# A change to a kernel

A Trainium2 kernel in raw Bass. Each change is traced through the code before it is run; then its result is given, and at the end why.

## The inputs

From the reference program:

~~~python
kernel_name = 'mk_xattn_ffn_d2_seqx_r8_ec6e37'
~~~

The reference program's inputs, by name, type and shape:

~~~text
x: float32 [4, 512, 128]
ctx_1024: float32 [4, 154, 128]
mask_BxS2_if0: int32 [4, 154]
L0_xattn_Wk: float32 [128, 128]
L0_xattn_bk: float32 [128]
L0_xattn_Wv: float32 [128, 128]
L0_xattn_bv: float32 [128]
L0_xattn_Wq: float32 [128, 128]
L0_xattn_bq: float32 [128]
L0_xattn_Woff: float32 [80, 128]
L0_xattn_boff: float32 [80]
L0_xattn_Wo: float32 [128, 128]
L0_xattn_bo: float32 [128]
L0_ffn_gate_w: float32 [32, 128]
L0_ffn_w1: float32 [32, 128, 96]
L0_ffn_w3: float32 [32, 128, 96]
L0_ffn_w2: float32 [32, 96, 128]
L0_ffn_e_bias: float32 [32]
L1_xattn_Wq: float32 [16, 128, 8]
L1_xattn_bq: float32 [16, 8]
L1_xattn_Wk: float32 [16, 128, 8]
L1_xattn_bk: float32 [16, 8]
L1_xattn_Wv: float32 [16, 128, 8]
L1_xattn_bv: float32 [16, 8]
L1_xattn_gamma: float32 [128]
L1_xattn_beta: float32 [128]
L1_ffn_gate_W: float32 [8, 128]
L1_ffn_W_gate: float32 [8, 512, 128]
L1_ffn_W_up: float32 [8, 512, 128]
L1_ffn_W_down: float32 [8, 128, 512]
~~~

## The kernel

This version passes the check below. Parts that the changes do not touch are left out, as marked.

~~~python
import math
from collections import namedtuple
from contextlib import ExitStack
import concourse.bass as bass
from concourse import mybir
F32 = mybir.dt.float32
F32R = mybir.dt.float32r
BF16 = mybir.dt.bfloat16
I32 = mybir.dt.int32
U32 = mybir.dt.uint32
ALU = mybir.AluOpType
ACT = mybir.ActivationFunctionType
AX_X = mybir.AxisListType.X
P = 128
B, S, D = 4, 512, 128
M = 154
H, HD = 16, 8
NK = 5
QT = S // P
GH = 4
NG = H // GH
HK = H * NK
CW = 162
# ... lines 24 to 31 left out
class Steps:
    def __init__(self, eng, sem):
        self.eng, self.sem, self.n = eng, sem, 0
    def tick(self, ins):
        self.n += 1
        return ins.then_inc(self.sem, 1)
    def settle(self):
        if self.n:
            self.eng.wait_ge(self.sem, self.n)
    def link(self, ins):
        self.tick(ins)
        self.settle()
def seq_kernel(nc, a, out):
    ctx = ExitStack()
    with ctx:
        def sb(name, shape, dt=F32, where=ctx):
            return where.enter_context(nc.sbuf_tensor(name, shape, dt))
# ... lines 49 to 65 stand in the diff
        wo = sb("wo", [D, D])
        bkv = sb("bkv", [1, 2 * D])
# ... lines 68 to 74 left out
        bv1 = sb("bv1", [1, NG * P])
# ... lines 76 to 113 left out
        cpad = lsb("cpad", [D, CW])
        cprev = lsb("cprev", [D, CW])
        ctailp = lsb("ctailp", [D, P])
        ctail = lsb("ctail", [D, 2, P])
        mski = lsb("mski", [HK, M], I32)
        mskf = lsb("mskf", [HK, M])
        len3 = lsb("len3", [HK, 4])
        T1 = lsb("T1", [P, 3, 2, H * 32], BF16)
        T2 = lsb("T2", [P, 3, NG, P], BF16)
# ... lines 123 to 126 left out
        V1 = lsb("V1", [P, NG * P])
        att = lsb("att", [P, QT, D])
# ... lines 129 to 142 stand in the diff
        tabf, tabr = xnT, qT
        pk = asb("pk", [P, NK, 2, QT * GH, HD])
        vv0 = asb("vv0", [P, NK, 2, QT * GH, HD])
        pkr = asb("pkr", [P, NK, 2, QT * GH])
        sc = asb("sc", [P, NK, QT * GH])
        ee = asb("ee", [P, NK, QT * GH])
        coef = asb("coef", [P, 2, NK, 2, QT * GH])
        sm = asb("sm", [P, 3, QT * GH])
        ctok = asb("ctok", [P, QT, D])
        ctxT = yT
        vv = (vv0, vv1)
        a_ctx.close()
        c_ctx = ExitStack()
# ... lines 156 to 207 left out
        consts_in = sem("consts_in")
        late_consts_in = sem("late_consts_in")
        experts0_in = sem("experts0_in")
        setup_pool = sem("setup_pool")
        consts_made = sem("consts_made")
        experts0_split = sem("experts0_split")
# ... lines 214 to 220 stand in the diff
            s_a s_b s_c e_a e_b e_c ot_ps ot_ev ott_ps att_step att_normed gamma_step cost_read kept bias_added out_in
            act_step dve_step pool_step comb_step split_step arrived""".split()
        s = {n: sem(n) for n in names}
# ... lines 224 to 229 stand in the diff
        sk_dve = sem("sk_dve")
        sk_row_in = sem("sk_row_in")
        sk_row_exp = sem("sk_row_exp")
        sk_row_sum = sem("sk_row_sum")
        sk_row_ln = sem("sk_row_ln")
        sk_part_max = sem("sk_part_max")
        sk_turned = sem("sk_turned")
        sk_col_max = sem("sk_col_max")
        sk_col_spread = sem("sk_col_spread")
        sk_col_in = sem("sk_col_in")
        sk_col_exp = sem("sk_col_exp")
        sk_part_sum = sem("sk_part_sum")
        sk_col_sum = sem("sk_col_sum")
        sk_ones = sem("sk_ones")
        sk_log_in = sem("sk_log_in")
        sk_log_exp = sem("sk_log_exp")
        block = ctx.enter_context(nc.Block())
        INV_SQRT = 1.0 / math.sqrt(HD)
        def finish_turn(eng, name):
            eng.drain().then_inc(s["arrived"], 1)
            eng.wait_ge(go[name], 1)
            eng.sem_clear(go[name])
        @block.sync
        def _(sp):
            def load_batch(b):
                sp.dma_start(XI[:], a["x"][bass.ds(b, 1)].rearrange("a (t p) d -> p (a t) d", p=P)).then_inc(s["next_in"], 16)
                sp.dma_start(cpad[:], a["ctxp"][bass.ds(b, 1)].rearrange("a p m -> (a p) m")).then_inc(s["next_in"], 16)
# ... lines 257 to 266 stand in the diff
            late = [(ident3[:], a["ident3"]), (erow[:], a["erow"]), (lower[:], a["lower"]), (wo[:], a["wo"]),
                    (bo[:], a["bo"]), (wq1[:], a["wq1"]), (wk1[:], a["wk1"]), (wv1[:], a["wv1"]),
                    (bqk1[:], a["bqk1"]), (bv1[:], a["bv1"]), (gamma[:], a["gamma"]), (beta[:], a["beta"]),
                    (gw0[:], a["gw0"]), (eb0[:], a["eb0"]), (gw1[:], a["gw1"])]
            assert len(late) == N_LATE
            for dst, src in late:
                sp.dma_start(dst, src).then_inc(late_consts_in, 16)
            sp.dma_start(wg0r[:], a["wg0"]).then_inc(experts0_in, 16)
            sp.dma_start(wu0r[:], a["wu0"]).then_inc(experts0_in, 16)
            sp.dma_start(wd0[:], a["wd0"]).then_inc(experts0_in, 16)
            def next_turn():
                sp.wait_ge(s["arrived"], 4)
# ... lines 279 to 298 stand in the diff
            next_turn()
            def load_expert(e):
                w = e % WSLOTS
                cols = slice(e * F1D, (e + 1) * F1D)
                sp.dma_start(wg1r[:, w, :], a["wg1"][:, cols]).then_inc(expert_in[e], 16)
                sp.dma_start(wu1r[:, w, :], a["wu1"][:, cols]).then_inc(expert_in[e], 16)
                sp.dma_start(wd1[:, w], a["wd1"][:, e * (F1D // P):(e + 1) * (F1D // P)]).then_inc(expert_in[e], 16)
# ... lines 306 to 308 left out
            for e in range(WSLOTS, E1):
                sp.wait_ge(s["d_ps"], CHUNKS * B * (e - WSLOTS + 1))
                load_expert(e)
            for i, slot in enumerate(SLOTS):
                sp.wait_ge(s["x_sum"], i + 1)
                sp.dma_start(out[i:i + 1].rearrange("a (t p) d -> p (a t) d", p=P), XR[:, slot * QT:(slot + 1) * QT])\
                  .then_inc(s["out_in"], 16)
            sp.wait_ge(s["out_in"], 16 * B)
        @block.gpsimd
        def _(pool):
            zeros = [T2, V2d, NMp, att]
            for z in zeros:
                pool.memset(z[:], 0.0).then_inc(setup_pool, 1)
            pool.memset(Kbd[:].bitcast(F32), 0.0).then_inc(setup_pool, 1)
# ... lines 323 to 336 stand in the diff
                    pool.tensor_tensor(tabr[:], tabf[:], T1[:, 0, ch], ALU.subtract).then_inc(s["tab_split"], 1)
                    pool.wait_ge(s["tab_split"], i + 1)
                    c.link(pool.tensor_copy(T1[:, 1, ch], tabr[:]))
                    pool.tensor_tensor(T1[:, 2, ch], tabr[:], T1[:, 1, ch], ALU.subtract).then_inc(s["tab_ready"], 1)
                    pool.wait_ge(s["tab_ready"], i + 1)
            def tail_of_previous():
                pool.tensor_copy(ctailp[:].rearrange("p (j r) -> p j r", j=GH),
                                 cprev[:, P + 1:P + 33].unsqueeze(1).to_broadcast([D, GH, 32])).then_inc(s["tailp"], 1)
            def combine():
# ... lines 346 to 351 stand in the diff
                    pool.wait_ge(s["vw_ready"], g + 1)
                    part = vv[g % 2][:].rearrange("p k s q c -> p (k s) (q c)")
                    for n in (5, 2, 1):
                        c.link(pool.tensor_tensor(part[:, 0:n], part[:, 0:n], part[:, n:2 * n], ALU.add))
                        if n == 5:
                            c.link(pool.tensor_tensor(part[:, 0:1], part[:, 0:1], part[:, 4:5], ALU.add))
                    pool.tensor_copy(ctok[:, :, g * GH * HD:(g + 1) * GH * HD],
                                     part[:, 0].rearrange("p (t c) -> p t c", t=QT)).then_inc(s["ctok_pool"], 1)
                    pool.wait_ge(s["ctok_pool"], g + 1)
            def split_queries():
                c = Steps(pool, s["split_step"])
                for g in range(NG):
                    pool.wait_ge(s["q1_ev"], g + 1)
                    c.link(pool.tensor_scalar(qhi[:, g % 2, :], qhi[:, g % 2, :].bitcast(F32), pcol[:, 3:4], None, ALU.mult))
# ... lines 366 to 370 left out
            def keep(slot):
                pool.tensor_tensor(XR[:, bass.ds(slot * QT, QT), :], XX[:, QT:],
                                   beta[:].unsqueeze(1).to_broadcast([P, QT, D]), ALU.add).then_inc(s["kept"], 1)
            def add_attention(slot, n):
# ... lines 375 to 378 left out
                rows = bass.ds(slot * QT, QT)
                pool.tensor_tensor(XR[:, rows, :], XR[:, rows, :], att[:], ALU.add).then_inc(s["x3_ready"], 1)
# ... lines 381 to 394 left out
            def split_input(i):
                rows = slice(SLOTS[i] * S, (SLOTS[i] + 1) * S)
                pool.tensor_copy(xhall[:, rows], XT3[:, rows]).then_inc(x_split, 1)
                pool.wait_ge(x_split, 2 * i + 1)
                pool.tensor_tensor(xlall[:, rows], XT3[:, rows], xhall[:, rows].bitcast(F32), ALU.subtract).then_inc(x_split, 1)
# ... lines 400 to 405 stand in the diff
                pool.wait_ge(experts0_split, n + 1)
                pool.tensor_tensor(low[:], raw[:], high[:].bitcast(F32), ALU.subtract).then_inc(experts0_low, 1)
# ... lines 408 to 436 left out
            for n in range(N_TANH):
                pool.wait_ge(s["t_ready"], n + 1)
                pool.tensor_tensor(gS[:, n % 3, :], gS[:, n % 3, :], tS[:, n % 3, :], ALU.mult).then_inc(s["p_ready"], 1)
# ... lines 440 to 443 left out
        def act_ffn(act, chunks, between):
# ... lines 445 to 451 left out
            act.copy(yT[:], PS[:, 3, :]).then_inc(s["yT_ready"], 1)
        @block.scalar
        def _(act):
            def deviation(n, tiles=slice(0, 2 * QT)):
                act.wait_ge(s["ln_var"], n)
                act.activation(std[:, tiles], var[:, tiles], ACT.Sqrt).then_inc(s["ln_std"], 1)
            def turned(n, dst, bank):
                act.wait_ge(s["xnT_ps"], n)
                act.copy(dst[:], PS[:, bank, :]).then_inc(s["xnT_ready"], 1)
            def sampling(prev, slot):
                for n in range(NG * NK + 1):
                    if prev and n in DEVIATIONS:
# ... lines 464 to 482 stand in the diff
                        act.activation(ee[:], sc[:], ACT.Exp, scale=0.5 * INV_SQRT).then_inc(s["sc_exp"], 1)
                if prev:
                    keys()
                    turned(1, pnT, 4)
                    finished(slot, 2)
                    values(5)
                act.wait_ge(s["sc_in"], NG)
                act.activation(ee[:], sc[:], ACT.Exp, scale=0.5 * INV_SQRT).then_inc(s["sc_exp"], 1)
                if prev:
# ... lines 492 to 495 left out
                if prev:
                    queries(range(2, NG))
            def finished(slot, n):
                act.wait_ge(s["xnT_ps"], n)
                act.copy(XT3[:, bass.ds(slot * S, S)], PS[:, 0, :])
                act.copy(yT[:], PS[:, 0, :]).then_inc(s["xnT_ready"], 1)
            def keys():
                for g in range(NG):
                    act.wait_ge(s["k1_ps"], 2 * (g // 2) + 2)
                    src = PS[:, K_BANK[g], (g % 2) * 256:(g % 2) * 256 + M]
                    act.activation(ktmp[:, g, :], src, ACT.Identity, bias=bqk1[:, 1, g:g + 1])
                    act.activation(khi[:, g, :], src, ACT.Identity, bias=bqk1[:, 1, g:g + 1]).then_inc(s["k1_ev"], 1)
            def values(bank):
                act.wait_ge(s["v1_ps"], 1)
# ... lines 510 to 542 left out
            def batch(prev, more=True, slot=None):
                norms, turns = (4, 3) if prev else (1, 1)
                def between(j):
                    if j == 0:
                        act.wait_ge(s["cbT_ps"], 1)
                        act.copy(cbT[:], PS[0:96, 3, :].bitcast(BF16)[:, 0:S]).then_inc(s["cbT_ready"], 1)
# ... lines 549 to 556 left out
                act.copy(xhi[:], PS[:, 0, :]).then_inc(s["xhi_ready"], 1)
# ... lines 558 to 562 left out
            act.wait_ge(consts_in, 16 * N_CONSTS)
# ... lines 564 to 566 left out
            act.copy(wg0h[:], wg0r[:]).then_inc(experts0_split, 1)
            act.copy(wu0h[:], wu0r[:]).then_inc(experts0_split, 1)
            finish_turn(act, "act")
            act.wait_ge(late_consts_in, 16 * N_LATE)
# ... lines 571 to 591 left out
            def gate(n):
# ... lines 593 to 596 left out
                if n < N_TANH:
# ... lines 598 to 600 left out
                    act.copy(g, PS[:, 1 + n % 2, :]).then_inc(s["g_read"], 1)
# ... lines 602 to 633 left out
        def dve_ffn(dve, chunks, between):
            for j in range(chunks):
                dve.wait_ge(s["sg_ready"], j + 1)
                dve.wait_ge(s["gu_ps"], j + 1)
                dve.tensor_tensor(sg[:, j % 2, :], sg[:, j % 2, :], PS[:, 1, :], ALU.mult).then_inc(s["h_used"], 1)
# ... lines 639 to 641 left out
                dve.tensor_tensor(hh[:, j % 2, :], sg[:, j % 2, :], PS[:, 2, :], ALU.mult).then_inc(s["h_ready"], 1)
                between(j)
        @block.vector
# ... lines 645 to 650 stand in the diff
                c.link(last)
                for t in tiles:
                    last = dve.bn_aggr(mv[:, t, :], st[:, t, :])
                c.link(last)
                r = slice(tiles[0], tiles[-1] + 1)
                dve.tensor_scalar(var[:, r], mv[:, r, 1], EPS, None, ALU.add).then_inc(s["ln_var"], 1)
            def norm_apply(c, src, dst, tiles, n):
                r = slice(tiles[0], tiles[-1] + 1)
                dve.wait_ge(s["ln_std"], n)
                c.link(dve.reciprocal(rstd[:, r], std[:, r]))
                for t in tiles:
                    last = dve.tensor_scalar(dst[:, t, :], src[:, t, :], mv[:, t, 0:1], rstd[:, t:t + 1],
                                             ALU.subtract, ALU.mult)
                return last
            def prepare(c, j, ln):
# ... lines 666 to 681 left out
                if j == OFF_SLOT:
# ... lines 683 to 686 left out
                    c.link(dve.tensor_tensor(v0[:], v0[:], locrow[:], ALU.add))
                if j == OFF_SLOT + 1:
                    c.link(dve.tensor_scalar(vi[:], v0[:], rlength, None, ALU.mult))
                    c.link(dve.scalar_tensor_tensor(out=v0[:], in0=vi[:], scalar=minus_length, in1=v0[:], op0=ALU.mult, op1=ALU.add))
                if j == OFF_SLOT + 2:
                    c.link(dve.tensor_scalar(v1[:], v0[:], rlength, 0.0, ALU.mult, ALU.is_lt))
                    c.link(dve.scalar_tensor_tensor(out=v0[:], in0=v1[:], scalar=length, in1=v0[:], op0=ALU.mult, op1=ALU.add))
                if j == OFF_SLOT + 3:
                    c.link(dve.tensor_scalar(v0[:], v0[:], float(M) / (M - 1), -0.5, ALU.mult, ALU.add))
                    c.link(dve.tensor_copy(vi[:], v0[:]))
                if j == OFF_SLOT + 4:
# ... lines 698 to 704 stand in the diff
                        dve.wait_ge(s["tab_ps"], i + 1)
                        if i:
# ... lines 707 to 709 left out
                        dve.tensor_copy(t4[:, :, :, 0, :], ps[:, 0]).then_inc(s["tab_f"], 1)
                        dve.wait_ge(s["tab_f"], 2 * i + 1)
# ... lines 712 to 724 stand in the diff
                norm_apply(c, att, att, range(QT), n).then_inc(s["att_normed"], 1)
            def residual_stats(c, slot, n):
                dve.wait_ge(s["x3_ready"], n)
                norm_stats(c, XR[:, bass.ds(slot * QT, QT), :], range(QT))
            def residual_normed(c, slot, n):
                norm_apply(c, XR[:, bass.ds(slot * QT, QT), :], xn, range(QT), n).then_inc(s["xn_ready"], 1)
            def costs(c, slot, n):
                dve.wait_ge(s["cost_out"], n)
                dve.tensor_scalar(CST[:, bass.ds(slot * QT, QT), :], PS[:, 1, 0:QT * E1].rearrange("p (t e) -> p t e", t=QT),
                                  -20.0, None, ALU.mult).then_inc(s["cost_read"], 1)
            def sampling(c, prev, slot):
                if prev:
# ... lines 737 to 740 left out
                def weigh(g):
# ... lines 742 to 745 left out
                    dve.tensor_tensor(sc[:], sc[:], sm[:, 0, :].unsqueeze(1).to_broadcast([P, NK, QT * GH]),
                                      ALU.subtract).then_inc(s["sc_in"], 1)
                def weights(g):
                    dve.wait_ge(s["sc_exp"], g + 1)
# ... lines 750 to 752 left out
                    if g >= 2:
                        dve.wait_ge(s["vw_ready"], g - 1)
                    c.link(dve.tensor_tensor(w[:, :, 0, :], ee[:],
                                             sm[:, 2, :].unsqueeze(1).to_broadcast([P, NK, QT * GH]), ALU.mult))
                    dve.tensor_tensor(w[:, :, 1, :], w[:, :, 0, :], dxg[:, g], ALU.mult).then_inc(s["coef_ready"], 1)
# ... lines 758 to 763 stand in the diff
                    dve.reduce_sum(ctok[:, :, g * GH * HD:(g + 1) * GH * HD],
                                   vv[g % 2][:].rearrange("p k s (t j) c -> p t (j c) (k s)", t=QT), AX_X)\
# ... lines 766 to 782 stand in the diff
                        norm_stats(c, att, range(QT))
                    if n == 5 and prev:
                        attention_normed(c, 2)
                    if n == 9 and prev:
                        residual_stats(c, slot, 1)
                    if n == 12 and prev:
                        residual_normed(c, slot, 3)
                    if n >= 2:
                        m = n - 2
# ... lines 792 to 804 stand in the diff
                        if g == NG - 1 and k == NK - 2:
                            dve.wait_ge(s["pt_used"], m + 1)
                            c.link(products(slice(0, NK - 1)))
                weights(NG - 1)
                combine_last()
                if prev:
                    costs(c, slot, 1)
# ... lines 812 to 814 left out
                c.tick(dve.tensor_tensor(XX[:, 0:QT], XI[:], PS[:, 1, :].rearrange("p (t d) -> p t d", t=QT), ALU.add))
# ... lines 816 to 849 left out
            def attend(c, j, plan=PLAN):
                for n, (kind, g, t) in enumerate(MAX_UNITS):
                    if n // plan.max_per_slot - 1 != j:
                        continue
                    bank = plan.max_banks[n % 2]
                    dve.wait_ge(s["mx_ps"], n + 1)
                    if kind == "turn":
                        dve.tensor_tensor(qf[:, g, :], qf[:, g, :].bitcast(F32), PS[:, bank, :], ALU.add).then_inc(s["mx_used"], 1)
                        continue
                    src = PS[:, bank:bank + 2, :].rearrange("p a (j m) -> p (a j) m", j=2)[:, :, 0:M]
                    dve.reduce_max(nmx[:, t, :], src, AX_X).then_inc(s["mx_used"], 1)
                    if t == QT - 1:
# ... lines 862 to 865 left out
                        dve.scalar_tensor_tensor(out=nm[:, :, :, 25], in0=nmx[:], scalar=-1.0, in1=nmh[:].bitcast(F32),
                                                 op0=ALU.mult, op1=ALU.subtract).then_inc(s["nm_ready"], 1)
                        dve.wait_ge(s["nm_ready"], g + 1)
                g, part = (j - plan.s_slot) // 3, (j - plan.s_slot) % 3
                if j > plan.s_slot and part == 0 and g <= NG:
                    m = g - 1
                    dve.wait_ge(s["ott_ps"], m + 1)
                    pt = PS[:, 4, :].rearrange("p (t j c) -> p t j c", t=QT, j=GH)
# ... lines 874 to 910 left out
            dve.wait_ge(late_consts_in, 16 * N_LATE)
# ... lines 912 to 921 left out
            for g in range(NG):
                dve.wait_ge(s["q1_ev"], g + 1)
                dve.scalar_tensor_tensor(out=qf[:, g, :], in0=qhi[:, g % 2, :].bitcast(F32), scalar=pcol[:, 3:4],
                                         in1=qtmp[:, g, :], op0=ALU.mult, op1=ALU.add).then_inc(s["qf_ready"], 1)
# ... lines 926 to 971 left out
            def column_logs(it):
# ... lines 973 to 975 left out
                dve.tensor_scalar(y, total.bitcast(I32), LN_SLOPE, LN_OFFSET, ALU.mult, ALU.add).then_inc(sk_log_in, 1)
# ... lines 977 to 1017 left out
            def add_result(r):
                e, slot = UNITS[RESULTS[r]]
# ... lines 1020 to 1022 left out
                for t in range(QT):
                    row = slot * QT + t
# ... lines 1025 to 1030 left out
            for n in range(N_CHUNKS):
# ... lines 1032 to 1042 left out
                dve.tensor_tensor(hq[:, n % 4, :], g, PS[:, 3 + n % 3, :], ALU.mult).then_inc(s["h_ready"], 1)
# ... lines 1044 to 1053 left out
        def pe_ffn(pe, chunks, wgh, wgl, wuh, wul, wd, turn_weights, between):
            def down(j):
                pe.wait_ge(s["h_ready"], j + 1)
                pe.matmul(PS[:, 3, :], wd[:, j, :], hh[:, j % 2, :], start=(j == 0), stop=(j == chunks - 1),
                          skip_group_check=True).then_inc(s["d_ps"], 1)
            for j in range(chunks):
# ... lines 1060 to 1073 left out
                for i in range(GH):
                    e = (GH * j + i) // (I0 // 32)
                    last = pe.matmul(PS[32 * i:32 * i + 32, 2, :], ident3b[:, e:e + 1].to_broadcast([96, 32]),
# ... lines 1077 to 1085 left out
            for t in range(QT):
                last = pe.transpose(PS[:, 0, t * P:(t + 1) * P], yT[:, t * P:(t + 1) * P], ident[:])
            last.then_inc(s["yt_ps"], 1)
# ... lines 1089 to 1095 stand in the diff
                    last = pe.transpose(PS[:, bank, t * P:(t + 1) * P], xn[:, t0 + t, :], ident[:])
                last.then_inc(s["xnT_ps"], 1)
# ... lines 1098 to 1107 left out
            def prepare(j, norms, turns, prev):
# ... lines 1109 to 1123 left out
                if j == OFF_SLOT:
                    if prev:
                        pe.wait_ge(s["att_step"], 2)
                    pe.matmul(PS[0:HK, 4, :], woff[:], qT[:], start=True, stop=True).then_inc(s["off_ps"], 1)
                for i, ch in enumerate((1, 0)):
                    if j == TABLE_SLOTS[i]:
                        if i == 0:
                            pe.wait_ge(s["off_read"], 1)
                            pe.wait_ge(s["tails"], 2)
# ... lines 1133 to 1136 left out
                        for n in range(2):
                            rows = cpad[:, n:n + P] if ch == 0 else ctail[:, n, :]
                            there = vrow[:, n:n + P] if ch == 0 else vtail[:, n, :]
                            o = PS[:, 4, n * 2 * D:(n + 1) * 2 * D]
                            pe.matmul(o, rows, wkv[:], start=True, stop=False)
                            last = pe.matmul(o, there, bkv[:], start=False, stop=True)
                        last.then_inc(s["tab_ps"], 1)
                if j == DX_SLOT:
                    if prev:
                        pe.wait_ge(s["att_step"], 4)
                    pe.wait_ge(s["off_ready"], 1)
                    for t in range(QT):
# ... lines 1149 to 1214 stand in the diff
                    last = pe.transpose(PS[:, 0, t * P:(t + 1) * P], ctok[:, t, :], ident[:])
                last.then_inc(s["ctxT_ps"], 1)
# ... lines 1217 to 1230 left out
            def values(bank):
                pe.wait_ge(s["tailp"], 1)
# ... lines 1233 to 1239 stand in the diff
                    if g == 1 and values_first:
                        pe.wait_ge(s["v1_ready"], 1)
                    pe.matmul(PS[:, 4 + g, :], wq1[:, g * P:(g + 1) * P], pnT[:], start=True, stop=True).then_inc(s["q1_ps"], 1)
            def attend(j, plan=PLAN):
                for n, (kind, g, t) in enumerate(MAX_UNITS):
                    if n // plan.max_per_slot - 1 != j:
                        continue
                    bank = plan.max_banks[n % 2]
# ... lines 1248 to 1270 left out
                if j >= plan.s_slot and g < NG and part == 0:
                    if plan is TAIL_PLAN:
                        pe.wait_ge(s["mx_used"], MAX_UNITS.index(("turn", g, 0)) + 1)
# ... lines 1274 to 1294 left out
            def batch(prev, more=True):
# ... lines 1296 to 1310 left out
                sampling(prev)
# ... lines 1312 to 1316 left out
                if prev:
                    attend(-1)
                    pe.wait_ge(s["k1_ev"], NG)
                pe.wait_ge(s["score_in"], 1)
                pe.wait_ge(s["xlo_ready"], 1)
# ... lines 1322 to 1328 stand in the diff
                finish_turn(pe, "pe")
            for j in range(C0):
# ... lines 1331 to 1333 left out
            pe.wait_ge(late_consts_in, 16 * N_LATE)
# ... lines 1335 to 1352 left out
            def down(n):
# ... lines 1354 to 1357 left out
                pe.matmul(PS[:, 6 + u % 2, :], wd1[:, UNITS[u][0] % WSLOTS, i, :], hq[:, n % 4, :], start=(i == 0),
                          stop=(i == CHUNKS - 1), skip_group_check=True).then_inc(s["d_ps"], 1)
# ... lines 1360 to 1366 left out
            for n in range(N_CHUNKS):
                u, i = n // CHUNKS, n % CHUNKS
                e, slot = UNITS[u]
                cs, rows = slice(i * P, (i + 1) * P), slice(slot * S, (slot + 1) * S)
                if i == 0:
                    pe.wait_ge(expert_in[e], 48)
                    pe.wait_ge(experts1_split, 4 * e + 4)
                    pe.wait_ge(x_split, 2 * SLOTS.index(slot) + 2)
# ... lines 1375 to 1392 left out
                if i == 2 and u < SINK:
                    pe.wait_ge(sk_part_max, u + 1)
                    pe.transpose(PS[0:E1, 0, 0:P], scol[:, 0, :], ident[:]).then_inc(sk_turned, 1)
                if i == 3 and u < SINK:
                    pe.wait_ge(sk_col_max, u + 1)
                    pe.matmul(PS[:, 0, P:P + E1], smx[:].to_broadcast([E1, P]), ident[0:E1, 0:E1], start=True, stop=True)\
# ... lines 1399 to 1402 left out
            for n in range(N_CHUNKS - LAG, N_CHUNKS):
                down(n)
# ... lines 1405 to 1412 stand in the diff
NORM_SLOT, TURN_SLOT, Q_SLOT, QT_SLOT, OFF_SLOT, TABLE_SLOTS, DX_SLOT = 10, 12, 14, 15, 17, (18, 20), 23
DEVIATIONS = (1, 4, 11)
SLOTS = [1, 2, 3, 0]
# ... lines 1416 to 1422 left out
UNITS = [(e, slot) for e in range(WSLOTS) for slot in SLOTS] + [(e, slot) for slot in SLOTS for e in range(WSLOTS, E1)]
RESULTS, RESULTS_AT = [], []
_queue = [u for slot in SLOTS for u, unit in enumerate(UNITS) if unit[1] == slot]
# ... lines 1426 to 1442 left out
_OUTS = [((B, S, D), "float32")]
def _layout(x, ctx_1024, mask_BxS2_if0, **w):
    import numpy as np
    f = np.float32
    def padded(m, slots, tail=()):
        fill = np.zeros(m.shape[:-1] + (32 - slots * HD,), f)
        fill[..., :len(tail)] = tail
        return np.concatenate([m] * slots + [fill], -1).reshape(m.shape[:-2] + (H * 32,))
    a = {}
    p = np.arange(P)
    a["ident"] = np.eye(P, dtype=f)
    a["ident3"] = np.tile(np.eye(32, dtype=f), (3, 1))
# ... lines 1455 to 1465 stand in the diff
    a["onerow"] = np.ones((1, P), f)
# ... lines 1467 to 1483 stand in the diff
    a["wk1"] = padded(t(w["L1_xattn_Wk"]), 3)
    a["wv1"] = padded(t(w["L1_xattn_Wv"]), 1)
    bq = padded(w["L1_xattn_bq"], 3).reshape(NG, P).T
    bk = padded(w["L1_xattn_bk"], 3, (1, 1)).reshape(NG, P).T
    a["bqk1"] = np.stack([bq, bk], 1)
    a["bv1"] = padded(w["L1_xattn_bv"], 1, (1,))[None]
    a["gamma"] = np.tile(w["L1_xattn_gamma"][None], (P, 1))
    a["beta"] = np.tile(w["L1_xattn_beta"][None], (P, 1))
    a["gw0"] = w["L0_ffn_gate_w"].T
    a["eb0"] = np.tile(w["L0_ffn_e_bias"][None], (P, 1))
    a["gw1"] = w["L1_ffn_gate_W"].T
    a["wg0"] = w["L0_ffn_w1"].transpose(1, 0, 2).reshape(D, -1)
    a["wu0"] = w["L0_ffn_w3"].transpose(1, 0, 2).reshape(D, -1)
# ... lines 1497 to 1518 left out
~~~

## The check

Each version is built for the chip and then run in the instruction-level simulator with its race detector on. The run must end, and the outputs must be finite and agree with the reference within bounds. A version can fail by a data race, a semaphore race, a deadlock, NaN or inf, wrong values, a read of memory that it has not written, or a refusal by the build. The simulator fills memory that was never written with NaN and refuses most reads of bytes that still belong to an earlier tile. The race detector takes semaphore waits and drains, with what follows from them, as order. Queue order serves between TensorE's matmuls and transposes, except in the row-tile case below; on another engine it does not order a compute instruction's write after an earlier compute instruction's read, whatever the distance. It also counts as data races, when nothing orders them, two engines on one PSUM bank and 32-partition quadrant, reads included; two matmuls from different row tiles of one tiling mode into one bank and quadrant; and two Pool instructions in which different Q7 cores both read or both write the same 16 partitions, the cores being counted from each operand's start partition. A wait on an engine's compute instruction covers its earlier compute instructions. Most reads of SBUF or PSUM bytes last written under another tensor's name are refused, padding included.

## Change 1, to the kernel above

~~~diff
--- before.py
+++ after.py
@@ -49,17 +49,21 @@
         def sem(name):
             return ctx.enter_context(nc.semaphore(name))
         PS = ctx.enter_context(nc.psum_tensor("PS", [P, 8, 512], F32))
+        index = nc.dram_tensor("index", [HK, S], BF16).ap()
         ident = sb("ident", [P, P])
         identb = sb("identb", [P, P], BF16)
         ident3 = sb("ident3", [3 * 32, 32])
         ident3b = sb("ident3b", [3 * 32, 32], BF16)
         pcol = sb("pcol", [P, 8])
+        jmask = sb("jmask", [P, GH])
+        jmaskb = sb("jmaskb", [P, GH], BF16)
         locrow = sb("locrow", [HK, S])
         erow = sb("erow", [P, 32])
         lower = sb("lower", [P, E1 * E1])
         onerow = sb("onerow", [1, P])
         vrow = sb("vrow", [1, CW])
         vtail = sb("vtail", [1, 2, P])
+        vtailp = sb("vtailp", [1, P])
         wkv = sb("wkv", [D, 2 * D])
         wq0 = sb("wq0", [D, D])
         woff = sb("woff", [D, HK])
@@ -129,14 +133,13 @@
         a_ctx = ExitStack()
         asb = lambda name, shape, dt=F32: sb(name, shape, dt, a_ctx)
         qT = asb("qT", [D, S])
-        v0 = asb("v0", [HK, S])
-        v1 = asb("v1", [HK, S])
-        vi = asb("vi", [HK, S], I32)
         dxf = asb("dxf", [HK, S])
         ibf = asb("ibf", [HK, S], BF16)
-        cbc = asb("cbc", [P, GH, S], BF16)
-        oh1 = asb("oh1", [P, 2, GH, S], BF16)
-        oh2 = asb("oh2", [P, 2, S], BF16)
+        with ExitStack() as off_ctx:
+            v0 = sb("v0", [HK, S], F32, off_ctx)
+            v1 = sb("v1", [HK, S], F32, off_ctx)
+            vi = sb("vi", [HK, S], I32, off_ctx)
+        oh = asb("oh", [P, SLOTS_OH, GH + 1, S], BF16)
         gs = asb("gs", [P, 2, S])
         qhg = asb("qhg", [P, NG, QT, GH * HD])
         dxg = asb("dxg", [P, NG, NK, QT * GH])
@@ -214,7 +217,7 @@
         experts0_low = sem("experts0_low")
         names = """next_in prev_in residual_made prev_used tails tailp tab_ps tab_f tab_split tab_ready ln_var ln_std xn_ready xnT_ps xnT_ready
             q_ps qT_ready qhg_ready off_ps off_read off_ready dxT_ps dxg_ready
-            bc_a bc_b bc_c ev_a ev_b oh_a oh_b oh_c g_ps g_ev pt_ps pt_used sc_in sc_exp coef_ready vw_ready ctok_pool ctok_ready
+            index_ready oh_in0 oh_in1 oh_in2 oh_in3 oh_main oh_tail vv_used g_ps g_ev pt_ps pt_used sc_in sc_exp coef_ready vw_ready ctok_pool ctok_ready
             ctxT_ps ctxT_ready y_ps xhi_ready xlo_ready lg_ps score_in cb3_ready cbT_ps cbT_ready
             gu_ps g_in sg_ready h_used h_ready d_ps g_read t_ready p_ready up_ps y_stored y_added acc_ps yT_ready yt_ps x_sum
             q1_ps q1_ev k1_ps k1_ev v1_ps v1_ready kbd_ready qf_ready mx_ps mx_used nm_ready qn_ready cost_out x3_ready
@@ -224,6 +227,7 @@
         turn_sems = range(s[names[0]].num, s[names[-1]].num + 1)
         assert [s[n].num for n in names] == list(turn_sems)
         go = {e: sem("go_" + e) for e in ("pe", "act", "dve", "pool")}
+        index_out = sem("index_out")
         expert_in = [sem("expert%d_in" % e) for e in range(E1)]
         experts1_split = sem("experts1_split")
         x_split = sem("x_split")
@@ -257,10 +261,26 @@
                 sp.dma_start(mski[:], a["mask"][bass.ds(b, 1)].rearrange("a p m -> (a p) m")).then_inc(s["next_in"], 16)
             def load_previous(b):
                 sp.dma_start(cprev[:], a["ctxp"][bass.ds(b, 1)].rearrange("a p m -> (a p) m")).then_inc(s["prev_in"], 16)
+            def store_index():
+                sp.wait_ge(s["index_ready"], 1)
+                sp.dma_start(index[:], ibf[:]).then_inc(index_out, 16)
+                sp.wait_ge(index_out, 16)
+                sp.sem_clear(index_out)
+            def spread_index():
+                for n in range(NG * NK):
+                    if n >= SLOTS_OH:
+                        sp.wait_ge(s["g_ps"], n - SLOTS_OH + 1)
+                    rows = index[GH * n:GH * n + GH]
+                    landed = s["oh_in%d" % (n % SLOTS_OH)]
+                    sp.dma_start(oh[:, n % SLOTS_OH, 0:GH, :], rows.unsqueeze(0).to_broadcast([P, GH, S]))\
+                      .then_inc(landed, 16)
+                    sp.dma_start(oh[:, n % SLOTS_OH, GH, :], rows.unsqueeze(0).to_broadcast([P // GH, GH, S]))\
+                      .then_inc(landed, 16)
             load_batch(0)
             consts = [(ident[:], a["ident"]), (wq0[:], a["wq0"]), (bq0[:], a["bq0"]), (bcol[:], a["bcol"]),
-                      (onerow[:], a["onerow"]), (woff[:], a["woff"]), (pcol[:], a["pcol"]), (locrow[:], a["locrow"]),
-                      (wkv[:], a["wkv"]), (bkv[:], a["bkv"]), (vrow[:], a["vrow"]), (vtail[:], a["vtail"])]
+                      (onerow[:], a["onerow"]), (woff[:], a["woff"]), (pcol[:], a["pcol"]), (jmask[:], a["jmask"]), (locrow[:], a["locrow"]),
+                      (wkv[:], a["wkv"]), (bkv[:], a["bkv"]), (vrow[:], a["vrow"]), (vtail[:], a["vtail"]),
+                      (vtailp[:], a["vtailp"])]
             assert len(consts) == N_CONSTS
             for dst, src in consts:
                 sp.dma_start(dst, src).then_inc(consts_in, 16)
@@ -279,20 +299,26 @@
                 sp.sem_clear(turn_sems)
                 for e in go:
                     sp.sem_inc(go[e], 1)
+            store_index()
             next_turn()
             for b in (0,):
+                spread_index()
                 sp.wait_ge(s["residual_made"], 1)
                 load_batch(b + 1)
                 load_previous(b)
                 sp.wait_ge(s["prev_in"], 16)
+                store_index()
                 next_turn()
             with sp.Fori(1, B - 1) as b:
+                spread_index()
                 sp.wait_ge(s["residual_made"], 1)
                 load_batch(b + 1)
                 sp.wait_ge(s["prev_used"], 1)
                 load_previous(b)
                 sp.wait_ge(s["prev_in"], 16)
+                store_index()
                 next_turn()
+            spread_index()
             sp.wait_ge(s["prev_used"], 1)
             load_previous(B - 1)
             sp.wait_ge(s["prev_in"], 16)
@@ -323,14 +349,14 @@
             pool.memset(Kb2[:].bitcast(F32), 0.0).then_inc(setup_pool, 1)
             pool.memset(XR[:, 0:QT, :], 0.0).then_inc(setup_pool, 1)
             pool.wait_ge(consts_in, 16 * N_CONSTS)
-            pool.tensor_copy(identb[:], ident[:]).then_inc(consts_made, 1)
+            pool.tensor_copy(jmaskb[:], jmask[:]).then_inc(consts_made, 1)
             pool.wait_ge(setup_pool, 7)
             def prepare():
                 c = Steps(pool, s["pool_step"])
                 pool.wait_ge(s["next_in"], 48)
                 for n in range(2):
-                    src = cpad[:, P + n:P + n + 32].unsqueeze(1).to_broadcast([D, GH, 32])
-                    pool.tensor_copy(ctail[:, n, :].rearrange("p (j r) -> p j r", j=GH), src).then_inc(s["tails"], 1)
+                    src = cpad[:, P + n:P + n + 32].unsqueeze(2).to_broadcast([D, 32, GH])
+                    pool.tensor_copy(ctail[:, n, :].rearrange("p (r j) -> p r j", j=GH), src).then_inc(s["tails"], 1)
                 for i, ch in enumerate((1, 0)):
                     pool.wait_ge(s["tab_f"], 2 * i + 2)
                     c.link(pool.tensor_copy(T1[:, 0, ch], tabf[:]))
@@ -346,6 +372,7 @@
                 c = Steps(pool, s["comb_step"])
                 for g in range(NG - 1):
                     pool.wait_ge(s["coef_ready"], g + 1)
+                    pool.wait_ge(s["vv_used"], NK * (g + 1))
                     w = coef[:, g % 2].rearrange("p k s q -> p (k s q)").unsqueeze(2).to_broadcast([P, NK * 2 * QT * GH, HD])
                     v = vv[g % 2][:].rearrange("p k s q c -> p (k s q) c")
                     pool.tensor_tensor(v, v, w, ALU.mult).then_inc(s["vw_ready"], 1)
@@ -400,6 +427,7 @@
             prepare()
             finish_turn(pool, "pool")
             pool.wait_ge(late_consts_in, 16 * N_LATE)
+            pool.tensor_copy(identb[:], ident[:]).then_inc(consts_made, 1)
             pool.tensor_copy(ident3b[:], ident3[:]).then_inc(consts_made, 1)
             add_bias()
             for n, (high, low, raw) in enumerate(((wg0h, wg0l, wg0r), (wu0h, wu0l, wu0r))):
@@ -464,19 +492,18 @@
                         i = DEVIATIONS.index(n)
                         deviation(i + 1, slice(QT, 2 * QT) if i == 0 else slice(0, QT))
                     if n < NG * NK:
-                        act.wait_ge(s["bc_a"], n + 1)
-                        if n >= 1:
-                            act.wait_ge(s["oh_a"], n)
-                        act.copy(cbc[:, 0:2, :], PS[:, 0:2, :]).then_inc(s["ev_a"], 1)
-                        act.wait_ge(s["bc_b"], n + 1)
-                        if n >= 1:
-                            act.wait_ge(s["oh_b"], n)
-                        act.copy(cbc[:, 2:4, :], PS[:, 2:4, :]).then_inc(s["ev_b"], 1)
+                        act.wait_ge(s["g_ps"], n + 1)
+                        if n >= 2:
+                            act.wait_ge(s["pt_ps"], n - 1)
+                        act.copy(gs[:, n % 2, :], PS[:, 5 + n % 2, :]).then_inc(s["g_ev"], 1)
                     if n >= 1:
-                        act.wait_ge(s["g_ps"], n)
-                        if n >= 3:
-                            act.wait_ge(s["pt_ps"], n - 2)
-                        act.copy(gs[:, (n - 1) % 2, :], PS[:, 5 + (n - 1) % 2, :]).then_inc(s["g_ev"], 1)
+                        m = n - 1
+                        g, k = m // NK, m % NK
+                        if k == 0 and g >= 2:
+                            act.wait_ge(s["ctok_pool"], g - 1)
+                        act.wait_ge(s["pt_ps"], m + 1)
+                        pt = PS[:, PT_BANK[m % 2], :].rearrange("p (q v s c) -> p v s q c", q=QT * GH, v=2, s=2)
+                        act.copy(vv[g % 2][:, k], pt[:, 1]).then_inc(s["vv_used"], 1)
                     if n > NK and n % NK == 2:
                         g = n // NK - 1
                         act.wait_ge(s["sc_in"], g + 1)
@@ -645,6 +672,7 @@
         def _(dve):
             dve.wait_ge(consts_in, 16 * N_CONSTS)
             dve.wait_ge(setup_pool, 7)
+            dve.wait_ge(consts_made, 1)
             def norm_stats(c, src, tiles):
                 for t in tiles:
                     last = dve.bn_stats(st[:, t, :], src[:, t, :])
@@ -698,7 +726,7 @@
                     c.link(dve.tensor_tensor(dxf[:], vi[:], v0[:], ALU.is_gt))
                     c.link(dve.tensor_tensor(v1[:], vi[:], dxf[:], ALU.subtract))
                 if j == OFF_SLOT + 5:
-                    c.tick(dve.tensor_scalar(ibf[:], v1[:], 1.0, None, ALU.add))
+                    dve.tensor_scalar(ibf[:], v1[:], 1.0, None, ALU.add).then_inc(s["index_ready"], 1)
                     dve.tensor_tensor(dxf[:], v0[:], v1[:], ALU.subtract).then_inc(s["off_ready"], 1)
                 for i in range(2):
                     if j == TABLE_SLOTS[i]:
@@ -712,13 +740,13 @@
                         dve.tensor_tensor(t4[:, :, :, 1, :], ps[:, 1], t4[:, :, :, 0, :], ALU.subtract).then_inc(s["tab_f"], 1)
                 if j == DX_SLOT:
                     dve.wait_ge(s["tab_ready"], 1)
-                    for h in range(GH):
-                        r = slice(32 * h, 32 * h + 32)
-                        for p in range(3):
-                            c.tick(dve.tensor_copy(T2[r, p, :, r], T1[r, p, 1, :].rearrange("p (g h c) -> p g h c", g=NG, h=GH)[:, :, h, :]))
+                    for p in range(3):
+                        c.tick(dve.tensor_tensor(T2[:, p].rearrange("p g (h c) -> p g h c", h=GH),
+                                                 T1[:, p, 1, :].rearrange("p (g h c) -> p g h c", g=NG, h=GH),
+                                                 jmaskb[:].unsqueeze(1).unsqueeze(3).to_broadcast([P, NG, GH, 32]), ALU.mult))
                     dve.wait_ge(s["dxT_ps"], 1)
                     for g in range(NG):
-                        src = PS[:, 4, 0:QT * HK].rearrange("p (t h k) -> p k t h", t=QT, k=NK)[:, :, :, g * GH:(g + 1) * GH]
+                        src = PS[:, 4, 0:QT * HK].rearrange("p (t g k h) -> p g k t h", t=QT, g=NG, k=NK)[:, g]
                         last = dve.tensor_copy(dxg[:, g].rearrange("p k (t h) -> p k t h", t=QT), src)
                     last.then_inc(s["dxg_ready"], 1)
             def attention_normed(c, n):
@@ -758,6 +786,7 @@
                 def combine_last():
                     g = NG - 1
                     dve.wait_ge(s["coef_ready"], NG)
+                    dve.wait_ge(s["vv_used"], NG * NK)
                     w = coef[:, g % 2].rearrange("p k s q -> p (k s q)").unsqueeze(2).to_broadcast([P, NK * 2 * QT * GH, HD])
                     v = vv[g % 2][:].rearrange("p k s q c -> p (k s q) c")
                     c.link(dve.tensor_tensor(v, v, w, ALU.mult))
@@ -766,17 +795,10 @@
                        .then_inc(s["ctok_ready"], 1)
                 for n in range(NG * NK + 2):
                     if n < NG * NK:
-                        dve.wait_ge(s["ev_a"], n + 1)
-                        if n >= 2:
-                            dve.wait_ge(s["g_ps"], n - 1)
-                        dve.tensor_scalar(oh1[:, n % 2, 0:2, :], cbc[:, 0:2, :], pcol[:, 0:1], None, ALU.is_equal)\
-                           .then_inc(s["oh_a"], 1)
-                        dve.wait_ge(s["bc_c"], n + 1)
-                        dve.tensor_scalar(oh2[:, n % 2, :], PS[:, 4, :], pcol[:, 1:2], None, ALU.is_equal)\
-                           .then_inc(s["oh_c"], 1)
-                        dve.wait_ge(s["ev_b"], n + 1)
-                        dve.tensor_scalar(oh1[:, n % 2, 2:4, :], cbc[:, 2:4, :], pcol[:, 0:1], None, ALU.is_equal)\
-                           .then_inc(s["oh_b"], 1)
+                        dve.wait_ge(s["oh_in%d" % (n % SLOTS_OH)], 32 * (n // SLOTS_OH + 1))
+                        tail, main = oh[:, n % SLOTS_OH, GH, :], oh[:, n % SLOTS_OH, 0:GH, :]
+                        dve.tensor_scalar(tail, tail, pcol[:, 1:2], None, ALU.is_equal).then_inc(s["oh_tail"], 1)
+                        dve.tensor_scalar(main, main, pcol[:, 0:1], None, ALU.is_equal).then_inc(s["oh_main"], 1)
                     if n == 1 and prev:
                         norm_apply(c, XX, xn, range(QT, 2 * QT), 1).then_inc(s["xn_ready"], 1)
                     if n == 2 and prev:
@@ -792,13 +814,11 @@
                         g, k = m // NK, m % NK
                         if k == 0 and g >= 1:
                             weights(g - 1)
-                            if g >= 2:
-                                dve.wait_ge(s["ctok_pool"], g - 1)
                         dve.wait_ge(s["pt_ps"], m + 1)
-                        pt = PS[:, 7, :].rearrange("p (q v s c) -> p v s q c", q=QT * GH, v=2, s=2)
+                        pt = PS[:, PT_BANK[m % 2], :].rearrange("p (q v s c) -> p v s q c", q=QT * GH, v=2, s=2)
                         q = qhg[:, g].rearrange("p t (j c) -> p (t j) c", j=GH)
-                        dve.tensor_tensor(pk[:, k], pt[:, 0], q.unsqueeze(1).to_broadcast([P, 2, QT * GH, HD]), ALU.mult)
-                        dve.tensor_copy(vv[g % 2][:, k], pt[:, 1]).then_inc(s["pt_used"], 1)
+                        dve.tensor_tensor(pk[:, k], pt[:, 0], q.unsqueeze(1).to_broadcast([P, 2, QT * GH, HD]), ALU.mult)\
+                           .then_inc(s["pt_used"], 1)
                         if k == NK - 1:
                             dve.wait_ge(s["pt_used"], m + 1)
                             weigh(g)
@@ -1089,7 +1109,6 @@
         @block.tensor
         def _(pe):
             pe.wait_ge(consts_in, 16 * N_CONSTS)
-            pe.wait_ge(consts_made, 1)
             def turn(norms, t0, bank):
                 pe.wait_ge(s["xn_ready"], norms)
                 for t in range(QT):
@@ -1149,66 +1168,45 @@
                         last = pe.transpose(PS[:, 4, t * HK:(t + 1) * HK], dxf[:, t * P:(t + 1) * P], ident[0:HK, 0:HK])
                     last.then_inc(s["dxT_ps"], 1)
             def sampling(prev):
-                for n in range(NG * NK + 2):
-                    if n == NG * NK + 1 and prev:
-                        pe.wait_ge(s["ev_b"], NG * NK)
+                for n in range(NG * NK + 1):
+                    if n == NG * NK and prev:
                         keys()
-                        pe.wait_ge(s["oh_c"], NG * NK)
                         turn(1, QT, 4)
                         turn(2, 0, 0)
                     if n < NG * NK:
-                        g, k = n // NK, n % NK
-                        row = lambda j: (GH * g + j) * NK + k
-                        if n >= 1:
-                            pe.wait_ge(s["ev_a"], n)
-                        for j in range(2):
-                            last = pe.matmul(PS[:, j, :], identb[0:HK, row(j):row(j) + 1].to_broadcast([HK, P]), ibf[:],
-                                             start=True, stop=True)
-                        last.then_inc(s["bc_a"], 1)
-                        if n >= 1:
-                            pe.wait_ge(s["ev_b"], n)
-                        for j in range(2, 4):
-                            last = pe.matmul(PS[:, j, :], identb[0:HK, row(j):row(j) + 1].to_broadcast([HK, P]), ibf[:],
-                                             start=True, stop=True)
-                        last.then_inc(s["bc_b"], 1)
-                        if n >= 1:
-                            pe.wait_ge(s["oh_c"], n)
-                        for j in range(4):
-                            last = pe.matmul(PS[32 * j:32 * j + 32, 4, :],
-                                             identb[0:HK, row(j):row(j) + 1].to_broadcast([HK, 32]), ibf[:],
-                                             start=True, stop=True)
-                        last.then_inc(s["bc_c"], 1)
-                    if 1 <= n <= NG * NK:
-                        m = n - 1
-                        g = m // NK
-                        o = PS[:, 5 + m % 2, :]
-                        if m >= 2:
-                            pe.wait_ge(s["g_ev"], m - 1)
-                        pe.wait_ge(s["oh_c"], m + 1)
+                        g, slot = n // NK, n % SLOTS_OH
+                        o = PS[:, 5 + n % 2, :]
+                        if n >= 2:
+                            pe.wait_ge(s["g_ev"], n - 1)
+                        pe.wait_ge(s["oh_tail"], n + 1)
                         for p in range(3):
-                            pe.matmul(o, T2[:, p, g, :], oh2[:, m % 2, :], start=(p == 0), stop=False, skip_group_check=True)
-                        pe.wait_ge(s["oh_a"], m + 1)
-                        pe.wait_ge(s["oh_b"], m + 1)
+                            pe.matmul(o, T2[:, p, g, :], oh[:, slot, GH, :], start=(p == 0), stop=False, skip_group_check=True)
+                        pe.wait_ge(s["oh_main"], n + 1)
                         for p in range(3):
                             for j in range(GH):
                                 h = GH * g + j
-                                last = pe.matmul(o[32 * j:32 * j + 32, :], T1[:, p, 0, 32 * h:32 * h + 32], oh1[:, m % 2, j, :],
+                                last = pe.matmul(o[32 * j:32 * j + 32, :], T1[:, p, 0, 32 * h:32 * h + 32], oh[:, slot, j, :],
                                                  start=False, stop=(p == 2), skip_group_check=True)
                         last.then_inc(s["g_ps"], 1)
-                    if n >= 2:
-                        m = n - 2
+                    if n >= 1:
+                        m = n - 1
                         pe.wait_ge(s["g_ev"], m + 1)
-                        if m >= 1:
-                            pe.wait_ge(s["pt_used"], m)
+                        if m >= 2:
+                            pe.wait_ge(s["pt_used"], m - 1)
+                            pe.wait_ge(s["vv_used"], m - 1)
                         for t in range(QT):
-                            last = pe.transpose(PS[:, 7, t * P:(t + 1) * P], gs[:, m % 2, t * P:(t + 1) * P], ident[:])
+                            last = pe.transpose(PS[:, PT_BANK[m % 2], t * P:(t + 1) * P], gs[:, m % 2, t * P:(t + 1) * P], ident[:])
                         last.then_inc(s["pt_ps"], 1)
                 if prev:
                     values(5)
                     pe.wait_ge(s["pt_used"], NG * NK)
+                    pe.wait_ge(s["vv_used"], NG * NK)
                     queries(True)
                     logits(2)
                     pe.wait_ge(s["cost_read"], 1)
+                else:
+                    pe.wait_ge(s["pt_used"], NG * NK)
+                    pe.wait_ge(s["vv_used"], NG * NK)
                 pe.wait_ge(s["ctok_pool"], NG - 1)
                 pe.wait_ge(s["ctok_ready"], 1)
                 for t in range(QT):
@@ -1233,7 +1231,7 @@
                 pe.matmul(PS[:, bank, :], cprev[:, 1:1 + P], wv1[:], start=True, stop=False)
                 pe.matmul(PS[:, bank, :], vrow[:, 1:1 + P], bv1[:], start=False, stop=True)
                 pe.matmul(PS[:, bank + 1, :], ctailp[:], wv1[:], start=True, stop=False)
-                pe.matmul(PS[:, bank + 1, :], vtail[:, 1, :], bv1[:], start=False, stop=True).then_inc(s["v1_ps"], 1)
+                pe.matmul(PS[:, bank + 1, :], vtailp[:], bv1[:], start=False, stop=True).then_inc(s["v1_ps"], 1)
             def queries(values_first):
                 pe.wait_ge(s["xnT_ready"], 1)
                 for g in range(NG):
@@ -1322,7 +1320,7 @@
                 if prev:
                     pe.sem_inc(s["prev_used"], 1)
                 else:
-                    pe.wait_ge(consts_made, 2)
+                    pe.wait_ge(consts_made, 3)
                     pe.wait_ge(experts0_low, 2)
                     pe.wait_ge(experts0_in, 48)
                 pe_ffn(pe, C0, wg0h, wg0l, wu0h, wu0l, wd0, turn_weights, between)
@@ -1405,8 +1403,10 @@
             for r, when in enumerate(RESULTS_AT):
                 if when == N_CHUNKS:
                     turn_result(r)
-N_CONSTS, N_LATE = 12, 15
+N_CONSTS, N_LATE = 14, 15
+SLOTS_OH = 4
 K_BANK = [3, 3, 2, 2]
+PT_BANK = (7, 1)
 Plan = namedtuple("Plan", "max_per_slot max_banks s_slot s_bank")
 PLAN = Plan(2, (4, 6), 10, 6)
 TAIL_PLAN = Plan(2, (2, 6), 3, 0)
@@ -1455,11 +1455,12 @@
     slot = (p % 32) // HD
     pc = np.zeros((P, 8), f)
     pc[:, 0] = p
-    pc[:, 1] = P + p % 32
-    pc[:, 2] = p % NK - (NK + 1) // 2
+    pc[:, 1] = P + p // GH
+    pc[:, 2] = p // GH % NK - (NK + 1) // 2
     pc[:, 3] = -(slot == 1).astype(f)
     pc[:, 4] = -(slot == 2).astype(f)
     a["pcol"] = pc
+    a["jmask"] = (p[:, None] % GH == np.arange(GH)).astype(f)
     a["locrow"] = np.tile(np.arange(S, dtype=f), (HK, 1))
     a["erow"] = np.tile(np.arange(32, dtype=f), (P, 1))
     a["lower"] = np.tile(np.tril(np.ones((E1, E1), f), -1).reshape(1, -1), (P, 1))
@@ -1467,17 +1468,19 @@
     v = np.zeros((1, CW), f)
     v[:, 1:1 + M] = 1
     a["vrow"] = v
-    a["vtail"] = np.stack([np.tile(v[:, P + n:P + n + 32], (1, GH)) for n in range(2)], 1)
+    a["vtail"] = np.stack([np.repeat(v[:, P + n:P + n + 32], GH, 1) for n in range(2)], 1)
+    a["vtailp"] = np.tile(v[:, P + 1:P + 33], (1, GH))
     a["wkv"] = np.concatenate([w["L0_xattn_Wk"].T, w["L0_xattn_Wv"].T], 1)
     a["wq0"] = w["L0_xattn_Wq"].T
-    a["woff"] = w["L0_xattn_Woff"].T
+    by_step = np.arange(HK).reshape(NG, GH, NK).transpose(0, 2, 1).reshape(-1)
+    a["woff"] = w["L0_xattn_Woff"].T[:, by_step]
     a["wo"] = w["L0_xattn_Wo"].T
     a["bkv"] = np.concatenate([w["L0_xattn_bk"], w["L0_xattn_bv"]])[None]
     a["bq0"] = w["L0_xattn_bq"][None]
     a["bo"] = np.tile(w["L0_xattn_bo"][None], (P, 1))
     bc = np.zeros((P, 2), f)
     bc[:, 0] = w["L0_xattn_bq"]
-    bc[:HK, 1] = w["L0_xattn_boff"]
+    bc[:HK, 1] = w["L0_xattn_boff"][by_step]
     a["bcol"] = bc
     t = lambda m: m.transpose(1, 0, 2)
     a["wq1"] = padded(t(w["L1_xattn_Wq"]), 3)
~~~

### Trace

1. The diff, in order.
- Allocations: DRAM `index` [80, 512] BF16; new `jmask`, `jmaskb`, `vtailp`; `v0`, `v1`, `vi` go into a closed inner context; `oh` [P, 4, 5, 512] BF16 replaces `cbc`, `oh1`, `oh2`.
- Semaphores: `index_ready`, `oh_in0..3`, `oh_main`, `oh_tail`, `vv_used` in the turn set; `index_out` outside it.
- SP: `store_index`, `spread_index`, and their calls around the turns.
- Pool: `jmaskb` made early, `identb` late; `ctail` is now (r j); `combine` waits on `vv_used`.
- ACT sampling: `gs` evacuation one trip earlier, and `vv` copied from `PT_BANK[m % 2]`.
- DVE: waits on `consts_made`, T2 by mask, `dxg` view, in-place one-hots, and `pk` only from the PT bank.
- PE: no index broadcast; transposes alternate banks 7 and 1; end waits; `vtailp`; `consts_made` 3.
- Layout: `N_CONSTS` 14, `pcol` columns 1 and 2, `jmask`, `vtail`, `vtailp`, `by_step`.

2. Space. Old: `v0`+`v1`+`vi` = 6144 bytes, `cbc` 4096, `oh1` 8192, `oh2` 2048, together 20480. New `oh`: 4*5*1024 = 20480, laid over the freed 6144. The arena does not grow; the constants add 512+16+8 bytes. Small.

3. Are the shared bytes of `v0`/`v1`/`vi` and `oh` safe? The `oh` DMAs of a turn are issued after `next_turn()`, which waits for `arrived` 4 and so follows `prepare`. In the other direction, `v0` is written in the next `prepare` on DVE, after DVE waited `pt_ps` 20, which follows every read of `oh` by PE. Each slot is fully rewritten by two DMAs before `dve.tensor_scalar(tail, tail, ...)` reads it: columns 0:GH by one and GH by the other. Closed by `oh_in`.

4. Slot counts. n=0: `oh_in0` gets 16+16, and DVE waits 32*(0+1). n=4: SP waits `g_ps` 1, so PE has finished slot 0 and DVE's wait at 32 has passed; then 64. n=19: slot 3, 32*5 = 160, SP having waited `g_ps` 16. Both DMAs of a slot are needed for the total, so the shared semaphore cannot pass early. `index_out` is waited at 16 and cleared by the same engine with nothing in flight. A later `store_index` waits `index_ready`, which DVE raises after it has waited for all 20 spreads. Closed.

5. Index meaning. `by_step` puts original column (4g+h)*5+k at (5g+k)*4+h, and SP reads rows 4n..4n+3 with n=5g+k. The `dxg` view "(t g k h)" agrees, as does `pcol[:, 2]` with p//4%5. For the tail, source [32, 4, 512] into 128 partitions gives partition p row p%4; `pcol[:, 1]` = 128+p//4, `ctail` (r j) and `jmask` p%4 agree. The two sides have different dims but equal counts (65536 elements each). The Trainium skill reports DMAs with the two sides' dims split differently, though it does not say what the builder checks. This stays a small doubt for the build.

6. Constants. The list counts 14: eight through `jmask`, then `locrow`, `wkv`, `bkv`, `vrow`, `vtail`, `vtailp`. `jmaskb` is `consts_made` 1, which DVE waits for; `identb` is 2 and `ident3b` 3, which PE waits for before `pe_ffn`. Any uses of `identb` by PE before that would be in left-out lines. `ctailp` stays (j r), and `vtailp` is tiled to match.

7. Can the loop deadlock? PE trip n needs `g_ev` n-1 and `oh_main` n+1, then for m=n-1 `g_ev` n, `pt_used` n-2, `vv_used` n-2. ACT trip n needs `g_ps` n+1, then `pt_ps` n. DVE trip n needs the spread n, then `pt_ps` n-1.
- Trip 12 on DVE: `weights(1)` waits `sc_exp` 2, given by ACT trip 12 after `pt_ps` 12. PE trip 12 needs `oh_main` 13, which DVE issued earlier in the same trip, and `pt_used` 10, from DVE trip 11. It moves.
- ACT at m=10 waits `ctok_pool` 1, which rests on `weights(0)` in DVE trip 7. It moves.
- Last: PE trip 20 runs `keys` and the turns, then transposes m=19; ACT trip 20 waits `pt_ps` 20. The body of PE `keys` is left out. No cycle appears in the printed lines.

8. Buffer reuse. `gs[n % 2]` is rewritten after `pt_ps` n-1, so transpose n-2 is done. Bank 5+n%2 is rewritten after `g_ev` n-1. For the PT bank, PE waits `pt_used` m-1 and `vv_used` m-1, so both readers of m-2 are done before m is written into the same bank. PE's writes are ordered against both readers.

9. Are the two readers of the PT bank ordered against each other? ACT at trip m+1:
`act.wait_ge(s["pt_ps"], m + 1)` then `act.copy(vv[g % 2][:, k], pt[:, 1])`.
DVE at trip m+2:
`dve.wait_ge(s["pt_ps"], m + 1)` then `dve.tensor_tensor(pk[:, k], pt[:, 0], ...)`.
Both views are of `PS[:, PT_BANK[m % 2], :]` over 128 partitions: one bank, all four quadrants. Columns v=0 and v=1 differ, but the Trainium skill's PSUM page says ScalarE-read with VectorE-read collides even at disjoint columns of the bank, and the check counts reads.

10. Is there an indirect order? For m=0 (bank 7), DVE trip 2 has waited `oh_in2`, a DMA with no `g_ps` wait at all, and `pt_ps` 1, from PE trip 1. Of ACT's signals that trip waited only `g_ev` 1 and no `vv_used`. So without `prev` DVE knows ACT only as far as the evacuation of n=0; the copy for m=0 comes later, in ACT trip 1. Conversely, ACT before that copy has waited `g_ps` 2 and `pt_ps` 1, which rest on `oh_main` 2 from DVE trip 1, before the product of m=0 in trip 2. Neither follows the other.

Middle trip m=7 (bank 1): PE's transpose 7 waited `vv_used` 6 and `pt_used` 6, and from these two waits only the readers through m=5 are known; DVE's spread 9 waited `g_ps` 6. The copy and product of m=7 are free to overlap. At m=5, 10, 15, `weights(g - 1)` waits `sc_exp` from a later ACT trip, and that does order the pair; it covers only those with k=0 and g>=1. For m=19 (bank 1), both again wait only `pt_ps` 20.

11. Do waits on `vv_used` in DVE help? The only one is in `combine_last`, after the loop. Pool waits `vv_used` in `combine`, but DVE meets Pool's signals only through `vw_ready`, for earlier groups. Before the change DVE alone read bank 7 in the sampling loop, product then copy; the move of the copy to ACT removed that order.

12. Weighing. The first fault met is the ScalarE/VectorE read pair on bank 7 at m=0, in the first sampled batch, unordered by the semaphores on any schedule and repeated at bank 1. The slot semaphores, permutation, space and loop waits hold in the printed lines; the second spread DMA's shapes are a lesser build doubt. The forecast is a data race by PSUM bank conflict.

Verdict before the run: it fails with a data race (chance of passing: 5 in 100).

### Result

The version failed with a data race.

~~~text
PsumBankConflict: PSUM bank conflict (core 0): Activation READ(PS) and the earlier DVE READ(PS) both use PSUM bank 7, partitions 0-31, and nothing orders them: the earlier instruction is DVE instruction #50 and engine Activation is only synchronized with DVE instructions through #47.
Prior Instruction I-2892 : DVE TensorTensor wait:S[pt_ps]>=1 out=[dt.float32@pk_set:[[1280, 128], [1, 256]]] in=[dt.float32@PS_set+3584:[[4096, 128], [8, 2], [32, 16], [1, 8]], dt.float32@qhg_set:[[512, 128], [0, 2], [1, 128]]] op=AluOpType.mult  update:S[pt_used]++1
Current Instruction I-937 : ACT TensorCopy wait:S[pt_ps]>=1 out=[dt.float32@vv0_set:[[1280, 128], [1, 256]]] in=[dt.float32@PS_set+3600:[[4096, 128], [8, 2], [32, 16], [1, 8]]]  update:S[vv_used]++1
~~~

## Trying a fix

Step 9 found this pair and step 10 showed that no indirect order exists: I-2892, the DVE product into `pk`, and I-937, the ACT copy into `vv0`, both read bank 7 after only `pt_ps` 1. DVE must wait for `vv_used` m + 1. The opposite wait would deadlock at ACT trip 7, before `sc_exp` 1.

~~~diff
--- before.py
+++ after.py
@@ -816,4 +816,5 @@
                             weights(g - 1)
                         dve.wait_ge(s["pt_ps"], m + 1)
+                        dve.wait_ge(s["vv_used"], m + 1)
                         pt = PS[:, PT_BANK[m % 2], :].rearrange("p (q v s c) -> p v s q c", q=QT * GH, v=2, s=2)
                         q = qhg[:, g].rearrange("p t (j c) -> p (t j) c", j=GH)
~~~

Each product now follows the ACT copy from the same bank, for both entries of `PT_BANK`, and PE already waits for both readers before it writes again. The copy of m is in ACT trip m + 1, which needs one-hots from DVE trip m + 1 at the latest, before the product in trip m + 2; `sc_exp` and `ctok_pool` also rest on earlier DVE work. No cycle appears. A second fault hidden behind the early stop, likely in left-out lines, is the main risk. Chance of passing: 77 in 100.

The patched version passed the check.

The patched version passed, so no race or deadlock shows with each product behind its copy; it was not run on a chip. The patch cures the fault and gives up only the freedom to run a product before its copy. One number in the cause is false: the opposite wait would stall in ACT trip 6, not "at ACT trip 7", since `pt_used` 6 comes after `weights(0)` in DVE trip 7.

## Why change 1 failed

The PSUM rule decides the case: two engines may not use one bank and 32-partition quadrant unordered, reads included. The check states it, and the Trainium skill's PSUM page backs it. In the kernel before the change DVE issued both of these reads of the bank, so the two were never on different engines.

A chip is harmed if the reads overlap: the PSUM page measured ScalarE-read with VectorE-read raising `PSUM_COLLISION`, mostly with wrong data, at disjoint columns too. No chip run of this kernel is shown.

The trace in hindsight. Steps 9 and 10 decided it, and the message confirms m=0.

One claim in step 10 is false: "it covers only those with k=0 and g>=1". ACT raises `sc_exp` 1 in trip 7 after copying m=6, and DVE waits for it in trip 7 before its product of m=5; so m=6 is ordered as well, and likewise m=11 and m=16 (k=1). The unordered pairs named, m=0, m=7 and m=19, stand.

Step 11 is also false where it says that DVE meets Pool's signals "only through `vw_ready`": with `prev`, `residual_stats` in DVE trip 9 waits for `x3_ready`, which Pool raises. That wait orders none of the named pairs: it is absent without `prev` and comes after the product of m=0, and Pool's `combine` cannot have got past `vv_used` 5 by then, since `coef_ready` 2 comes from DVE trip 12.

Step 5's doubt about the unequal DMA dims is settled for this build: the patched version keeps that line and passes. Step 6 left any early `identb` uses, and step 7 the body of `keys`, to unprinted lines; the passing run shows no failure from either. No second fault showed.

To carry over. When some of the reads of a PSUM bank move to another engine and both engines touch one 32-partition quadrant, check that one read is ordered after the other's completion, by a wait or a chain of waits, since a shared wait on the producer does not order the two reads. When adding that wait, check where it falls against signals the other engine needs from the same trip or a later one.
